# A change to a kernel

A Trainium2 kernel in raw Bass. Each change is traced through the code before it is run; then its result is given, and at the end why.

## The inputs

From the reference program:

~~~python
kernel_name = 'mk_recurrent_d1_jaxref_r4_831326'
_drawn_inputs = setup_inputs
def setup_inputs(seed: int=0):
    np.random.seed(seed)
    _w = jnp.asarray
    def _L0_attn_setup():
        import jax, jax.numpy as jnp
        import numpy as np
        from math import sqrt
        EMBED_DIM = 256
        NUM_HEADS = 16
        HEAD_DIM = EMBED_DIM // NUM_HEADS
        CAUSAL = True
        key = jax.random.key(seed)
        ks = jax.random.split(key, 5)
        B, S, E = (2, 512, EMBED_DIM)
        x = jax.random.normal(ks[0], (B, S, E), dtype=jnp.float32)
        scale = 1.0 / sqrt(E)
        Wq = jax.random.normal(ks[1], (E, E), dtype=jnp.float32) * scale
        Wk = jax.random.normal(ks[2], (E, E), dtype=jnp.float32) * scale
        Wv = jax.random.normal(ks[3], (E, E), dtype=jnp.float32) * scale
        Wo = jax.random.normal(ks[4], (E, E), dtype=jnp.float32) * scale
        return {'x': x, 'Wq': Wq, 'Wk': Wk, 'Wv': Wv, 'Wo': Wo}
    _L0_attn_in = _L0_attn_setup()
    def _L0_ffn_setup():
        import jax, jax.numpy as jnp
        import numpy as np
        DIM = 256
        HIDDEN = 768
        SCALE = 1.0 / 127.0
        def _dequant(w_int, dtype):
            return w_int.astype(dtype) * jnp.asarray(SCALE, dtype)
        key = jax.random.key(seed)
        k_x, k_g, k_u, k_d = jax.random.split(key, 4)
        x = jax.random.normal(k_x, (4, 512, DIM), dtype=jnp.float32)
        w_gate = jax.random.randint(k_g, (HIDDEN, DIM), -127, 128, dtype=jnp.int32)
        w_up = jax.random.randint(k_u, (HIDDEN, DIM), -127, 128, dtype=jnp.int32)
        w_down = jax.random.randint(k_d, (DIM, HIDDEN), -127, 128, dtype=jnp.int32)
        return {'x': x, 'w_gate': w_gate, 'w_up': w_up, 'w_down': w_down}
    _L0_ffn_in = _L0_ffn_setup()
    _d = {'L0_attn_x': _L0_attn_in['x'], 'L0_attn_Wq': _L0_attn_in['Wq'], 'L0_attn_Wk': _L0_attn_in['Wk'], 'L0_attn_Wv': _L0_attn_in['Wv'], 'L0_attn_Wo': _L0_attn_in['Wo'], 'L0_ffn_w_gate': _L0_ffn_in['w_gate'], 'L0_ffn_w_up': _L0_ffn_in['w_up'], 'L0_ffn_w_down': _L0_ffn_in['w_down']}
    _x0 = _d['L0_attn_x']
    _d['L0_attn_x'] = jax.random.normal(jax.random.fold_in(jax.random.key(seed), 1), (16, 512, 256), dtype=_x0.dtype)
    del _x0
    return _d
def setup_inputs(seed=0):
    import zlib
    import numpy as np
    out = dict(_drawn_inputs(seed))
    spreads = {}
    factors = {}
    for name, (base, spread) in spreads.items():
        noise = np.random.default_rng([zlib.crc32(name.encode()), seed]).standard_normal(out[name].shape)
        drawn = base * np.exp(spread * noise) if base else spread * noise
        out[name] = jnp.asarray(drawn.astype(out[name].dtype))
    for name, factor in factors.items():
        out[name] = (out[name] * factor).astype(out[name].dtype)
    return out
~~~

## The kernel

This version passes the check below.

~~~python
import concourse.bass as bass
from concourse import mybir
from contextlib import ExitStack
FP32, F32R, BF16, INT32 = mybir.dt.float32, mybir.dt.float32r, mybir.dt.bfloat16, mybir.dt.int32
ACT = mybir.ActivationFunctionType
ALU = mybir.AluOpType
AX = mybir.AxisListType
P = 128
B, S, E = 16, 512, 256
LOOPS = (B - 3) // 2
H = 16
D = E // H
F = 768
KT = E // P
FT = F // P
TT = S // P
PAIRS = H // 2
HALF = 2 * P
ROWS = 3 * D
STACK = 64
MROW = STACK - 2
VW = D + 1
SCALE_W = 1.0 / 127.0
SCALE_S = 1.0 / D ** 0.5
EPS = 1e-5
MASKED = -3.0e38
SEG = [(0,), (1,), (2, 3)]
COUNT = dict(
    f_tr=KT, f_qk=4, f_v=2, f_gu=2 * FT, f_dn=TT, f_op=TT, f_mt=1, f_sm=44, f_st=48, f_pv=12,
    d_ln=3, d_rs=1, d_rc=2, d_xn=1, d_xh=KT, d_xl=KT, d_qh=4, d_ql=4, d_v=2, d_t=2 * FT, d_a=2 * FT, d_h=2 * FT,
    d_hh=2 * FT, d_hl=2 * FT, d_t2=TT, d_g=TT, d_y=TT, d_fin=TT, d_nmh=1, d_nml=1, d_sm=44, d_ex=48,
    d_mk=12, d_ov=4, d_on=2, d_oh=2, d_ol=2)
def maxima_banks():
    banks = []
    for first in (0, PAIRS // 2):
        for parity in (0, 1):
            for i, together in ((0, 4), (1, 2), (2, 1), (3, 1)):
                for j in range(first, first + PAIRS // 2, together):
                    banks.append((i, parity, range(j, j + together)))
    return banks
MAXIMA = maxima_banks()
def merge(a, b):
    out, ta, tb = [], sum(c for c, _ in a), sum(c for c, _ in b)
    i = j = 0
    ca = cb = 0.0
    while i < len(a) or j < len(b):
        if j >= len(b) or (i < len(a) and ca / ta <= cb / tb):
            ca += a[i][0]
            out.append(a[i])
            i += 1
        else:
            cb += b[j][0]
            out.append(b[j])
            j += 1
    return out
SOFTMAX_ENDS = {6: "od", 8: "or", 9: "ob", 10: "on", 11: "os"}
def attention_units():
    units = []
    for n in range(13):
        if n < 12:
            for c in range(4):
                units.append(((.22, .16, .22)[n % 3], ("st", 0, 4 * n + c)))
        if n:
            units.append(((1.0, .8, 1.0)[(n - 1) % 3], ("pv", 0, n - 1)))
        if n in SOFTMAX_ENDS:
            units.append((0., (SOFTMAX_ENDS[n], 0, 0)))
    return units
def gated(ahead, first, last):
    units = []
    for k in range(first, last):
        units.append((.9, ("gu", ahead, k)))
        if k > 0:
            units.append((0., ("hs", ahead, k - 1)))
    return units
TAIL = 7
def schedule(parity, last=True, current=True, following=True, after_next=True):
    def one(kind, ahead, k, cost=0.):
        return [(cost, (kind, ahead, k))]
    attention = attention_units()
    tail = [(cost, (kind, -1, k)) for cost, (kind, _, k) in attention[-TAIL:]]
    head = merge(tail[:4], gated(0, 9, 11) + one("lb", 1, 0) + gated(0, 11, 12)) + one("tr", 1, 0) + one("tr", 1, 1)
    head += one("hs", 0, 11) + tail[4:] + one("od", -1, 1)
    fill = one("dn", 0, 2, 1.4) + one("or", -1, 1)
    fill += one("qk", 1, 0, 1.3) + one("ob", -1, 1) + one("qk", 1, 1, 1.3) + one("ls", 1, 0) + one("dn", 0, 3, 1.4)
    fill += one("on", -1, 1) + one("qk", 1, 2, 1.3) + one("os", -1, 1) + one("qk", 1, 3, 1.3) + one("ls", 1, 1)
    fill += one("v", 1, 0, 1.3) + one("v", 1, 1, 1.3)
    fill += [u for j in range(TT) for u in one("op", -1, j, .7)] + gated(1, 0, 2) + one("xc", 1, 0)
    maxima = [(.4, ("sm", 1, k)) for k in range(len(MAXIMA))]
    maxima[10:10] = one("ld", 2, 0)
    ffn = gated(1, 2, 6) + one("hs", 1, 5) + one("gu", 1, 6, .9) + one("dn", 1, 0, 1.4) + one("dn", 1, 1, 1.4) + one("hs", 1, 6)
    fill += merge(maxima, ffn) + one("gu", 1, 7, .9) + one("mt", 1, 0) + gated(1, 8, 9) + one("la", 2, 0)
    units, n = [], FIRST_BANK[parity]
    for _, u in head + merge(attention[:-TAIL], fill):
        bank = None
        if u[0] in RELEASED:
            bank = n % RING
            n += 1
        if {-1: last, 0: current, 1: following, 2: after_next}[u[1]]:
            units.append((*u, bank))
    return units
RELEASED = dict(tr="d_xl", qk="d_ql", v="d_v", gu="d_h", dn="d_g", op="d_y", mt="d_nml", sm="d_sm", st="d_ex")
RING = 7
TURNS = sum(COUNT[f"f_{kind}"] for kind in RELEASED)
FIRST_BANK = (0, TURNS % RING)
def build(nc, x, wqT, wkT, wvT, woT, wgT, wuT, wdT, out, scratch_qk, scratch_o, scratch_r):
    with ExitStack() as ctx:
        def sb(name, shape, dt=FP32):
            return ctx.enter_context(nc.sbuf_tensor(name, shape, dt))
        def bank(name):
            return ctx.enter_context(nc.psum_tensor(name, [P, 512], FP32))
        def sem(name):
            return ctx.enter_context(nc.semaphore(name))
        W = {w: [sb(f"w{w}_{part}", [P, k, n]) for part in ("hi", "lo")]
             for w, k, n in (("k", KT, E), ("q", KT, E), ("v", KT, E), ("g", KT, F), ("u", KT, F), ("d", FT, E), ("o", KT, E))}
        X = [sb(f"x{i}", [P, TT, E]) for i in range(2)]
        XIN = sb("x_in", [P, TT, E])
        XN = sb("xn", [P, TT, E])
        STATS = sb("stats", [P, TT, 6])
        MV = sb("mv", [P, TT, 2])
        VAR = sb("var", [P, TT])
        RSTD = sb("rstd", [P, TT])
        MINUS_HALF = sb("minus_half", [P, TT])
        XT = [sb(f"xt_{part}", [P, KT, S]) for part in ("hi", "lo")]
        QKP = [sb(f"qk_{part}", [P, 2, S]) for part in ("hi", "lo")]
        QS = [sb(f"q_stack{i}", [P, PAIRS, S]) for i in range(2)]
        KS = [sb(f"k_stack{i}", [P, PAIRS, S]) for i in range(2)]
        V = [sb(f"v{i}", [P, TT, H, VW]) for i in range(2)]
        MX = sb("row_max", [P, 64])
        NM = [sb(f"neg_max_{part}", [64, P]) for part in ("hi", "lo")]
        PR = sb("probs", [P, 2, 4, 512])
        O = sb("o", [P, 2, S])
        OC = sb("o_compact", [P, S])
        SUMS = sb("sums", [64, 64])
        RSUMS = sb("sum_reciprocals", [64, 64])
        RDEN = sb("o_reciprocals", [P, S])
        OT = [sb(f"o_{part}", [P, KT, S]) for part in ("hi", "lo")]
        T = sb("tanh", [P, 2, HALF])
        HF = sb("h", [P, 2, HALF])
        HT = [sb(f"h_{part}", [P, FT, HALF]) for part in ("hi", "lo")]
        T2 = sb("tanh_out", [P, E])
        GATES = sb("gates", [P, 2, TT, E])
        G = [GATES[:, i, :, :] for i in range(2)]
        Y = sb("y", [P, 2, E])
        LOW = sb("low_parts", [P, 4])
        LOW1 = sb("low_parts_all", [1, 1])
        FLAG = sb("low_parts_used", [1, 1], INT32)
        IDF = sb("identity", [P, P])
        IDB = sb("identity_bf16", [P, P], BF16)
        MASK = sb("causal_mask", [P, 4, P], BF16)
        ZERO = sb("zeros", [P, 512], BF16)
        BANKS = [bank(f"bank{i}") for i in range(RING)]
        PVB = bank("values")
        sems = {name: sem(name) for name in COUNT}
        s_flag = sem("s_flag")
        s_const, s_fixed, s_passed = sem("s_const"), sem("s_fixed"), sem("s_passed")
        s_w = {w: sem(f"s_w{w}") for w in W}
        c_wf, c_wh, c_wl = sem("c_wf"), sem("c_wh"), sem("c_wl")
        s_xc, s_sum, s_rst = sem("s_xc"), sem("s_sum"), sem("s_rst")
        s_x, s_out, s_m = sem("s_x"), sem("s_out"), sem("s_m")
        s_qkst = [sem(f"s_qkst{i}") for i in range(2)]
        s_stack = [sem(f"s_stack{i}") for i in range(2)]
        s_ost = [sem(f"s_ost{i}") for i in range(2)]
        s_oc = [sem(f"s_oc{i}") for i in range(2)]
        def r(ap):
            return ap.bitcast(F32R)
        def nth(name, beta, k):
            return beta * COUNT[name] + k + 1
        def wait(e, s, value, apart=False):
            if isinstance(value, int) and value <= 0:
                return
            e.wait_ge(s, value)
            if (apart or e is nc.sync) and not isinstance(value, int):
                e.sem_inc(s_passed, 1)
        def after(e, name, beta, k, apart=False):
            wait(e, sems[name], nth(name, beta, k), apart)
        def signal(ins, name):
            ins.then_inc(sems[name], 1)
        def parts_product(dst, lhs, rhs, start, stop, parts=((0, 0), (0, 1), (1, 0))):
            for j, (a, b) in enumerate(parts):
                last = nc.tensor.matmul(dst, r(lhs[a]), r(rhs[b]), start=start and j == 0,
                                        stop=stop and j == len(parts) - 1)
            return last
        def weights_split(e, beta, w):
            if isinstance(beta, int) and beta == 0:
                wait(e, c_wl, ORDER.index(w) + 1)
        short = [False]
        def u_ld(en, e, beta, par, k, bank, prev):
            if en == "sp":
                after(e, "d_xn", beta - 1, 0)
                wait(e, s_xc, 16 * beta)
                e.dma_start(XIN[:], x[beta].rearrange("(t p) e -> p t e", p=P)).then_inc(s_x, 16)
        def u_xc(en, e, beta, par, k, bank, prev):
            if en == "sp":
                wait(e, s_out, 32 * (beta - 1))
                wait(e, s_x, 16 * (beta + 1))
                e.dma_start(X[par][:], XIN[:]).then_inc(s_xc, 16)
        def u_la(en, e, beta, par, k, bank, prev):
            if en == "dve":
                wait(e, s_x, 16 * (beta + 1))
                for t in range(TT):
                    last = e.bn_stats(STATS[:, t, :], XIN[:, t, :])
                signal(last, "d_ln")
                after(e, "d_ln", beta, 0, apart=True)
                for t in range(TT):
                    last = e.bn_aggr(MV[:, t, :], STATS[:, t, :])
                signal(last, "d_ln")
                after(e, "d_ln", beta, 1)
                signal(e.tensor_scalar_add(VAR[:], MV[:, :, 1], EPS), "d_ln")
            elif en == "pool":
                after(e, "d_ln", beta, 2)
                signal(e.tensor_tensor(RSTD[:], VAR[:], MINUS_HALF[:], ALU.pow), "d_rs")
        def u_lb(en, e, beta, par, k, bank, prev):
            if en == "dve":
                after(e, "d_rs", beta, 0)
                after(e, "f_tr", beta - 1, KT - 1)
                for t in range(TT):
                    last = e.tensor_scalar(XN[:, t, :], XIN[:, t, :], MV[:, t, 0:1], RSTD[:, t:t + 1],
                                           ALU.subtract, ALU.mult)
                signal(last, "d_xn")
        def u_tr(en, e, beta, par, k, bank, prev):
            if en == "pe":
                after(e, "d_xn", beta, 0)
                prev(e)
                for t in range(TT):
                    last = e.transpose(bank[:, t * P:(t + 1) * P], XN[:, t, k * P:(k + 1) * P], IDF[:])
                signal(last, "f_tr")
            elif en == "act":
                after(e, "f_tr", beta, k)
                signal(e.activation(r(XT[0][:, k, :]), bank[:], ACT.Copy), "d_xh")
            elif en == "dve":
                after(e, "d_xh", beta, k)
                signal(e.tensor_tensor(r(XT[1][:, k, :]), bank[:], XT[0][:, k, :], ALU.subtract), "d_xl")
        def u_qk(en, e, beta, par, k, bank, prev):
            w, m, slot = "kqkq"[k], k // 2, k % 2
            if en == "pe":
                after(e, "d_xl", beta, KT - 1)
                weights_split(e, beta, w)
                prev(e)
                for t in range(KT):
                    last = parts_product(bank[:], [part[:, t, m * P:(m + 1) * P] for part in W[w]],
                                         [part[:, t, :] for part in XT], t == 0, t == KT - 1)
                signal(last, "f_qk")
            elif en == "act":
                after(e, "f_qk", beta, k)
                wait(e, s_qkst[slot], 64 * beta + 32 * m)
                signal(e.activation(r(QKP[0][:, slot, :]), bank[:], ACT.Copy), "d_qh")
            elif en == "dve":
                after(e, "d_qh", beta, k)
                signal(e.tensor_tensor(r(QKP[1][:, slot, :]), bank[:], QKP[0][:, slot, :], ALU.subtract), "d_ql")
            elif en == "sp":
                wait(e, s_stack[m], 192 * beta)
                after(e, "d_ql", beta, k)
                for part in range(2):
                    e.dma_start(scratch_qk[slot, part, m * P:(m + 1) * P, :], QKP[part][:, slot, :])\
                     .then_inc(s_qkst[slot], 16)
        def u_ls(en, e, beta, par, k, bank, prev):
            if en == "sp":
                for slot in range(2):
                    wait(e, s_qkst[slot], 64 * beta + 32 * (k + 1))
                half = slice(k * PAIRS // 2, (k + 1) * PAIRS // 2)
                for which, stack, order in ((0, KS[par], (0, 0, 1)), (1, QS[par], (0, 1, 0))):
                    for slot, part in enumerate(order):
                        rows = scratch_qk[which, part].rearrange("(pair parity d) s -> parity d pair s", parity=2, d=D)
                        for parity in range(2):
                            at = 64 * parity + D * slot
                            e.dma_start(stack[at:at + D, half, :], rows[parity][:, half, :]).then_inc(s_stack[k], 16)
        def u_v(en, e, beta, par, k, bank, prev):
            if en == "pe":
                weights_split(e, beta, "v")
                prev(e)
                for j in range(2):
                    t = 2 * k + j
                    for kt in range(KT):
                        last = parts_product(bank[:, j * E:(j + 1) * E], [part[:, kt, t * P:(t + 1) * P] for part in XT],
                                             [part[:, kt, :] for part in W["v"]], kt == 0, kt == KT - 1)
                signal(last, "f_v")
            elif en == "act":
                after(e, "f_v", beta, k)
                for j in range(2):
                    last = e.activation(V[par][:, 2 * k + j, :, 0:D],
                                        bank[:, j * E:(j + 1) * E].rearrange("p (h d) -> p h d", d=D), ACT.Copy)
                signal(last, "d_v")
        def u_gu(en, e, beta, par, k, bank, prev):
            half, f = divmod(k, FT)
            slot = k % 2
            if en == "pe":
                weights_split(e, beta, "u")
                prev(e)
                for j, w in enumerate("gu"):
                    for kt in range(KT):
                        last = parts_product(bank[:, j * HALF:(j + 1) * HALF],
                                             [part[:, kt, f * P:(f + 1) * P] for part in W[w]],
                                             [part[:, kt, half * HALF:(half + 1) * HALF] for part in XT],
                                             kt == 0, kt == KT - 1, ((0, 0), (0, 1), (1, 0))[:2 if short[0] else 3])
                signal(last, "f_gu")
            elif en == "act":
                after(e, "f_gu", beta, k)
                after(e, "d_h", beta, k - 2)
                signal(e.activation(T[:, slot, :], bank[:, 0:HALF], ACT.Tanh, scale=0.5 * SCALE_W), "d_t")
            elif en == "dve":
                after(e, "d_t", beta, k)
                signal(e.scalar_tensor_tensor(out=T[:, slot, :], in0=T[:, slot, :], scalar=1.0, in1=bank[:, 0:HALF],
                                              op0=ALU.add, op1=ALU.mult), "d_a")
                after(e, "d_a", beta, k)
                after(e, "d_hl", beta, k - 2)
                signal(e.scalar_tensor_tensor(out=HF[:, slot, :], in0=bank[:, HALF:2 * HALF],
                                              scalar=0.5 * SCALE_W * SCALE_W, in1=T[:, slot, :],
                                              op0=ALU.mult, op1=ALU.mult), "d_h")
        def u_hs(en, e, beta, par, k, bank, prev):
            f, slot = k % FT, k % 2
            if en == "act":
                if k == FT:
                    after(e, "f_dn", beta, 1)
                after(e, "d_h", beta, k)
                signal(e.activation(r(HT[0][:, f, :]), HF[:, slot, :], ACT.Copy), "d_hh")
            elif en == "pool":
                after(e, "d_hh", beta, k)
                signal(e.tensor_tensor(r(HT[1][:, f, :]), HF[:, slot, :], HT[0][:, f, :], ALU.subtract), "d_hl")
        def u_dn(en, e, beta, par, k, bank, prev):
            half, j = divmod(k, 2)
            if en == "pe":
                after(e, "d_hl", beta, half * FT + FT - 1)
                weights_split(e, beta, "d")
                prev(e)
                for f in range(FT):
                    last = parts_product(bank[:, 0:E], [part[:, f, j * P:(j + 1) * P] for part in HT],
                                         [part[:, f, :] for part in W["d"]], f == 0, f == FT - 1,
                                         ((0, 0), (1, 0), (0, 1))[:2 if short[0] else 3])
                signal(last, "f_dn")
            elif en == "act":
                after(e, "f_dn", beta, k)
                after(e, "d_g", beta, k - 1)
                signal(e.activation(T2[:], bank[:, 0:E], ACT.Tanh, scale=0.5 * SCALE_W), "d_t2")
            elif en == "dve":
                after(e, "d_t2", beta, k)
                signal(e.scalar_tensor_tensor(out=G[par][:, k, :], in0=T2[:], scalar=1.0, in1=bank[:, 0:E],
                                              op0=ALU.add, op1=ALU.mult), "d_g")
        def u_sm(en, e, beta, par, k, bank, prev):
            i, parity, pairs = MAXIMA[k]
            keys, n = P * (i + 1), len(pairs)
            low = 64 * parity
            scores = bank[:, 0:n * keys].rearrange("p (n t) -> p n t", n=n)
            if en == "pe":
                if k % (len(MAXIMA) // 2) == 0:
                    wait(e, s_stack[2 * k // len(MAXIMA)], 192 * (beta + 1))
                prev(e)
                for j, pair in enumerate(pairs):
                    nc.tensor.matmul(scores[:, j, :], r(QS[par][low:low + MROW, pair, i * P:(i + 1) * P]),
                                     r(KS[par][low:low + MROW, pair, 0:keys]), start=j == 0, stop=False,
                                     skip_group_check=True)
                last = nc.tensor.matmul(scores[:, :, i * P:keys], IDB[:], MASK[:, 0:n, :], start=False, stop=True,
                                        skip_group_check=True)
                signal(last, "f_sm")
            elif en == "dve":
                after(e, "f_sm", beta, k)
                at = parity * 32 + pairs[0] * 4 + i
                signal(e.tensor_reduce(MX[:, at:at + 4 * (n - 1) + 1:4], scores, axis=AX.X, op=ALU.max), "d_sm")
        def u_mt(en, e, beta, par, k, bank, prev):
            if en == "pe":
                prev(e)
                after(e, "d_sm", beta, len(MAXIMA) - 1, apart=True)
                signal(e.transpose(bank[0:64, 0:P], MX[:], IDF[:]), "f_mt")
            elif en == "act":
                after(e, "f_mt", beta, 0)
                wait(e, s_m, 64 * beta)
                signal(e.activation(r(NM[0][:]), bank[0:64, 0:P], ACT.Copy, scale=-1.0), "d_nmh")
            elif en == "dve":
                after(e, "d_nmh", beta, 0)
                signal(e.scalar_tensor_tensor(out=r(NM[1][:]), in0=bank[0:64, 0:P], scalar=-1.0, in1=NM[0][:],
                                              op0=ALU.mult, op1=ALU.subtract), "d_nml")
            elif en == "sp":
                after(e, "d_nml", beta, 0)
                for parity in range(2):
                    for part in range(2):
                        row = 64 * parity + MROW + part
                        e.dma_start(QS[par][row:row + 1, :, :].rearrange("o a (i s) -> o (a i) s", i=TT),
                                    NM[part][32 * parity:32 * parity + 32, :]).then_inc(s_m, 16)
        def segment_offsets(seg):
            at = 0
            for j in SEG[seg]:
                yield j, at, S - j * P
                at += S - j * P
        def u_st(en, e, beta, par, k, bank, prev):
            g, rest = divmod(k, 12)
            seg, c = divmod(rest, 4)
            n = 3 * g + seg
            head = 4 * g + c
            low, pair = 64 * (head % 2), head // 2
            width = sum(w for _, _, w in segment_offsets(seg))
            if en == "pe":
                if k == 0:
                    wait(e, s_m, 64 * (beta + 1))
                prev(e)
                for j, at, w in segment_offsets(seg):
                    last = nc.tensor.matmul(bank[:, at:at + w], r(KS[par][low:low + STACK, pair, j * P:(j + 1) * P]),
                                            r(QS[par][low:low + STACK, pair, j * P:S]), start=True, stop=True)
                signal(last, "f_st")
            elif en == "act":
                if c == 0:
                    after(e, "f_pv", beta, n - 2)
                after(e, "f_st", beta, k)
                signal(e.activation(PR[:, n % 2, c, 0:width], bank[:, 0:width], ACT.Exp, scale=SCALE_S), "d_ex")
            elif en == "pool" and c == 3:
                after(e, "d_ex", beta, k, apart=True)
                tiles = len(SEG[seg])
                diag = PR[:, n % 2, :, :].rearrange("p c (b s) -> p c b s", s=HALF)[:, :, 0:tiles, 0:P]
                signal(e.affine_select(out=diag, in_=diag, compare_op=ALU.is_ge, fill=0.0, base=0,
                                       pattern=[[0, 4], [0, tiles], [1, P]], channel_multiplier=-1), "d_mk")
        def u_pv(en, e, beta, par, k, bank, prev):
            g, seg = divmod(k, 3)
            if en == "pe":
                if k == 0:
                    after(e, "d_v", beta, 1)
                if seg == 0:
                    after(e, "d_ov", beta, g - 1)
                after(e, "d_mk", beta, k)
                for j, at, w in segment_offsets(seg):
                    for c in range(4):
                        last = nc.tensor.matmul(PVB[32 * c:32 * c + VW, j * P:S], V[par][:, j, 4 * g + c, :],
                                                PR[:, k % 2, c, at:at + w], start=j == 0, stop=j == TT - 1)
                signal(last, "f_pv")
            elif en == "act" and seg == 2:
                wait(e, s_ost[g % 2], 32 * beta + 16 * (g // 2))
                after(e, "f_pv", beta, k)
                signal(e.activation(O[:, g % 2, :], PVB[:], ACT.Copy), "d_ov")
            elif en == "sp" and seg == 2:
                wait(e, s_oc[g // 2], 32 * beta)
                after(e, "d_ov", beta, g)
                e.dma_start(scratch_o[g * P:(g + 1) * P, :], O[:, g % 2, :]).then_inc(s_ost[g % 2], 16)
        def heads8(k):
            return scratch_o[k * 2 * P:(k + 1) * 2 * P, :].rearrange("(h r) s -> h r s", r=32)
        def u_od(en, e, beta, par, k, bank, prev):
            if en == "sp":
                for m in range(2):
                    wait(e, s_ost[m], 32 * beta + 16 * (k + 1))
                after(e, "d_ol", beta, k - 1)
                e.dma_start(SUMS[:], heads8(k)[:, D, :].rearrange("h (a s) -> h a s", s=64)).then_inc(s_sum, 16)
                e.dma_start(OC[:], heads8(k)[:, 0:D, :]).then_inc(s_oc[k], 16)
        def u_or(en, e, beta, par, k, bank, prev):
            if en == "dve":
                wait(e, s_sum, 32 * beta + 16 * (k + 1))
                signal(e.reciprocal(RSUMS[:], SUMS[:]), "d_rc")
            elif en == "sp":
                after(e, "d_rc", beta, k)
                e.dma_start(scratch_r[k].rearrange("h (a s) -> (h a) s", s=64), RSUMS[:]).then_inc(s_rst, 16)
        def u_ob(en, e, beta, par, k, bank, prev):
            if en == "sp":
                wait(e, s_rst, 32 * beta + 16 * (k + 1))
                e.dma_start(RDEN[:], scratch_r[k].rearrange("h (o s) -> h o s", o=1).to_broadcast([8, D, S])).then_inc(s_oc[k], 16)
        def u_on(en, e, beta, par, k, bank, prev):
            if en == "pool":
                wait(e, s_oc[k], 32 * (beta + 1))
                signal(e.tensor_tensor(OC[:], OC[:], RDEN[:], ALU.mult), "d_on")
        def u_os(en, e, beta, par, k, bank, prev):
            if en == "act":
                after(e, "d_on", beta, k)
                signal(e.activation(r(OT[0][:, k, :]), OC[:], ACT.Copy), "d_oh")
            elif en == "dve":
                after(e, "d_oh", beta, k)
                signal(e.tensor_tensor(r(OT[1][:, k, :]), OC[:], OT[0][:, k, :], ALU.subtract), "d_ol")
        def u_op(en, e, beta, par, k, bank, prev):
            if en == "pe":
                after(e, "d_ol", beta, 1)
                prev(e)
                for kt in range(KT):
                    last = parts_product(bank[:, 0:E], [part[:, kt, k * P:(k + 1) * P] for part in OT],
                                         [part[:, kt, :] for part in W["o"]], kt == 0, kt == KT - 1)
                signal(last, "f_op")
            elif en == "dve":
                after(e, "f_op", beta, k)
                after(e, "d_fin", beta, max(k - 2, -1))
                signal(e.scalar_tensor_tensor(out=Y[:, k % 2, :], in0=bank[:, 0:E], scalar=0.5 * SCALE_W, in1=G[par][:, k, :],
                                              op0=ALU.mult, op1=ALU.mult), "d_y")
            elif en == "pool":
                after(e, "d_y", beta, k)
                if k == 0:
                    wait(e, s_xc, 16 * (beta + 1))
                signal(e.tensor_tensor(X[par][:, k, :], Y[:, k % 2, :], X[par][:, k, :], ALU.add), "d_fin")
            elif en == "sp" and k % 2:
                after(e, "d_fin", beta, k)
                e.dma_start(out[beta].rearrange("(t p) e -> p t e", p=P)[:, k - 1:k + 1, :],
                            X[par][:, k - 1:k + 1, :]).then_inc(s_out, 16)
        def u_wt(en, e, beta, par, k, bank, prev):
            w, src, stage, free = WEIGHTS[k]
            if en == "sp":
                wait(e, c_wl, free)
                dst = stage if src.dtype == FP32 else stage.bitcast(INT32)
                e.dma_start(dst.rearrange("p (t n) -> p t n", t=src.shape[0] // P),
                            src.rearrange("(t p) n -> p t n", p=P)).then_inc(s_w[w], 16)
            elif en == "act":
                if src.dtype == FP32:
                    e.wait_ge(s_w[w], 16)
                else:
                    e.wait_ge(c_wf, "gud".index(w) + 1)
                e.activation(r(W[w][0][:]).rearrange("p t n -> p (t n)"), stage, ACT.Copy).then_inc(c_wh, 1)
            elif en == "dve":
                e.wait_ge(s_w[w], 16)
                if src.dtype != FP32:
                    e.tensor_copy(stage, stage.bitcast(INT32)).then_inc(c_wf, 1)
                e.wait_ge(c_wh, k + 1)
                e.tensor_tensor(r(W[w][1][:]).rearrange("p t n -> p (t n)"), stage,
                                W[w][0][:].rearrange("p t n -> p (t n)"), ALU.subtract).then_inc(c_wl, 1)
        def u_fl(en, e, beta, par, k, bank, prev):
            if en == "dve":
                e.wait_ge(c_wl, len(W))
                for i, w in enumerate("gud"):
                    e.tensor_reduce(LOW[:, i:i + 1], W[w][1][:].rearrange("p t n -> p (t n)"), axis=AX.X, op=ALU.max,
                                    apply_absolute_value=True).then_inc(s_flag, 1)
                e.wait_ge(s_flag, 3)
                e.tensor_reduce(LOW[:, 3:4], LOW[:, 0:3], axis=AX.X, op=ALU.max).then_inc(s_flag, 1)
                e.wait_ge(s_flag, 5)
                e.tensor_reduce(LOW1[:], bank[0:1, 0:P], axis=AX.X, op=ALU.max).then_inc(s_flag, 1)
                e.wait_ge(s_flag, 6)
                e.tensor_scalar(FLAG[:], LOW1[:], 0.0, None, ALU.is_gt).then_inc(s_flag, 1)
            elif en == "pe":
                e.wait_ge(s_flag, 4)
                e.transpose(bank[0:1, 0:P], LOW[:, 3:4], IDF[:]).then_inc(s_flag, 1)
        UNIT = dict(wt=u_wt, ld=u_ld, la=u_la, lb=u_lb, tr=u_tr, qk=u_qk, ls=u_ls, v=u_v, gu=u_gu, hs=u_hs, dn=u_dn, sm=u_sm,
                    mt=u_mt, st=u_st, pv=u_pv, od=u_od, ob=u_ob, on=u_on, os=u_os, op=u_op, xc=u_xc)
        UNIT["or"] = u_or
        def step(en, e, b, parity, units, users):
            for kind, ahead, k, n in units:
                def prev(e, n=n):
                    if n in users:
                        last, last_ahead, last_k = users[n]
                        after(e, RELEASED[last], b + last_ahead, last_k)
                UNIT[kind](en, e, b + ahead, (parity + ahead) % 2, k, None if n is None else BANKS[n], prev)
                if n is not None:
                    users[n] = (kind, ahead, k)
            return {n: (kind, ahead - 1, k) for n, (kind, ahead, k) in users.items()}
        stage_p = PR[:].rearrange("p a b c -> p (a b c)")
        stage_g = GATES[:].rearrange("p a t e -> p (a t e)")
        WEIGHTS = [
            ("k", wkT, stage_p[:, 0:512], 0), ("q", wqT, stage_p[:, 512:1024], 0), ("v", wvT, stage_p[:, 1024:1536], 0),
            ("g", wgT, stage_p[:, 1536:3072], 0), ("u", wuT, stage_g[:, 0:1536], 0),
            ("o", woT, stage_p[:, 3072:3584], 0), ("d", wdT, stage_p[:, 0:1536], 3)]
        ORDER = [w for w, *_ in WEIGHTS]
        def first_step(en, e):
            if en != "pool":
                for k in ((0, 1, 2, 3, 4, 5) if en == "sp" else (0, 1, 2)):
                    u_wt(en, e, 0, 0, k, None, None)
            if en in ("act", "sp"):
                e.wait_ge(s_const, 14)
            units = schedule(1, last=False, current=False)
            at = {(kind, k): i for i, (kind, _, k, _) in enumerate(units)}
            cut, cut2 = at["v", 0], at["sm", 0]
            users = step(en, e, -1, 1, units[:cut], {})
            for k in (3, 4):
                if en != "sp":
                    u_wt(en, e, 0, 0, k, None, None)
            users = {n: (kind, ahead + 1, k) for n, (kind, ahead, k) in users.items()}
            users = step(en, e, -1, 1, units[cut:cut2], users)
            for k in (5, 6):
                if en != "sp" or k == 6:
                    u_wt(en, e, 0, 0, k, None, None)
            users = {n: (kind, ahead + 1, k) for n, (kind, ahead, k) in users.items()}
            return step(en, e, -1, 1, units[cut2:], users)
        def later_steps(en, e, users):
            users = step(en, e, 0, 0, schedule(0, last=False), users)
            with e.Fori(0, LOOPS) as pair:
                b = 2 * pair + 1
                after_one = step(en, e, b, 1, schedule(1), dict(users))
                step(en, e, b + 1, 0, schedule(0), after_one)
            for b in range(2 * LOOPS + 1, B + 1):
                ends = schedule(b % 2, current=b < B, following=b + 1 < B, after_next=b + 2 < B)
                users = step(en, e, b, b % 2, ends, users)
        def run(en, e):
            if en in ("sp", "dve", "pool"):
                for kind in ("ld", "la"):
                    UNIT[kind](en, e, 0, 0, 0, None, None)
            users = first_step(en, e)
            if en in ("act", "sp"):
                wait(e, c_wl, len(W))
            u_fl(en, e, 0, 0, 0, PVB, None)
            if en != "pe":
                later_steps(en, e, users)
                return
            e.wait_ge(s_const, 14)
            e.wait_ge(s_flag, 7)
            large = e.value_load(FLAG[0:1, 0:1], min_val=0, max_val=1)
            with e.If(large):
                short[0] = False
                later_steps(en, e, dict(users))
            with e.Else():
                short[0] = True
                later_steps(en, e, dict(users))
        block = ctx.enter_context(nc.Block())
        @block.gpsimd
        def _(e):
            e.memset(IDF[:], 0.0).then_inc(s_const, 1)
            e.memset(IDB[:], 0.0).then_inc(s_const, 1)
            e.memset(MASK[:], 0.0).then_inc(s_const, 1)
            e.memset(ZERO[:], 0.0).then_inc(s_const, 1)
            e.memset(MINUS_HALF[:], -0.5).then_inc(s_const, 1)
            e.wait_ge(s_const, 5)
            for m in (IDF, IDB):
                e.affine_select(out=m[:], in_=m[:], compare_op=ALU.not_equal, fill=1.0, base=0,
                                pattern=[[-1, P]], channel_multiplier=1).then_inc(s_const, 1)
            e.affine_select(out=MASK[:], in_=MASK[:], compare_op=ALU.is_ge, fill=MASKED, base=0,
                            pattern=[[0, 4], [-1, P]], channel_multiplier=1).then_inc(s_const, 1)
            for stack in KS:
                e.memset(stack[:], 1.0).then_inc(s_const, 1)
            for stack in QS:
                e.memset(stack[:], 0.0).then_inc(s_const, 1)
            for v in V:
                e.memset(v[:], 1.0).then_inc(s_const, 1)
            run("pool", e)
        @block.sync
        def _(e):
            run("sp", e)
            e.wait_ge(s_out, 32 * B)
        @block.scalar
        def _(e):
            run("act", e)
        @block.vector
        def _(e):
            run("dve", e)
        @block.tensor
        def _(e):
            e.wait_ge(s_const, 8)
            nc.tensor.matmul(PVB[:], ZERO[:, 0:P], ZERO[:], start=True, stop=True).then_inc(s_fixed, 1)
            run("pe", e)
_IN = [("x", "L0_attn_x"), ("wqT", "L0_attn_Wq"), ("wkT", "L0_attn_Wk"), ("wvT", "L0_attn_Wv"), ("woT", "L0_attn_Wo"),
       ("wgT", "L0_ffn_w_gate"), ("wuT", "L0_ffn_w_up"), ("wdT", "L0_ffn_w_down")]
def kernel(**inputs):
    import numpy as np
    import concourse.bacc as bacc
    from concourse.bass_utils import run_bass_kernel_spmd
    nc = bacc.Bacc("TRN2", target_bir_lowering=False, num_devices=1, dynamic_dma_scratch_size=1024)
    arrays, args = {}, []
    for name, source in _IN:
        a = np.asarray(inputs[source])
        a = np.ascontiguousarray(a if name == "x" else a.T)
        arrays[name] = a
        args.append(nc.dram_tensor(name, a.shape, mybir.dt.from_np(a.dtype), kind="ExternalInput").ap())
    out = nc.dram_tensor("out", [B, S, E], FP32, kind="ExternalOutput").ap()
    scratch_qk = nc.dram_tensor("scratch_qk", [2, 2, E, S], FP32).ap()
    scratch_o = nc.dram_tensor("scratch_o", [H * 32, S], FP32).ap()
    scratch_r = nc.dram_tensor("scratch_r", [KT, 8, S], FP32).ap()
    build(nc, *args, out, scratch_qk, scratch_o, scratch_r)
    r = run_bass_kernel_spmd(nc, [arrays], core_ids=[0])
    return r.results[0]["out"]
~~~

## The check

Each version is built for the chip and then run in the instruction-level simulator with its race detector on. The run must end, and the outputs must be finite and agree with the reference within bounds. A version can fail by a data race, a semaphore race, a deadlock, NaN or inf, wrong values, a read of memory that it has not written, or a refusal by the build. The simulator fills memory that was never written with NaN and refuses most reads of bytes that still belong to an earlier tile.

## Change 1, to the kernel above

~~~diff
--- before.py
+++ after.py
@@ -78,7 +78,7 @@
         return [(cost, (kind, ahead, k))]
     attention = attention_units()
     tail = [(cost, (kind, -1, k)) for cost, (kind, _, k) in attention[-TAIL:]]
-    head = merge(tail[:4], gated(0, 9, 11) + one("lb", 1, 0) + gated(0, 11, 12)) + one("tr", 1, 0) + one("tr", 1, 1)
+    head = one("lb", 1, 0) + merge(tail[:4], gated(0, 9, 12)) + one("tr", 1, 0) + one("tr", 1, 1)
     head += one("hs", 0, 11) + tail[4:] + one("od", -1, 1)
     fill = one("dn", 0, 2, 1.4) + one("or", -1, 1)
     fill += one("qk", 1, 0, 1.3) + one("ob", -1, 1) + one("qk", 1, 1, 1.3) + one("ls", 1, 0) + one("dn", 0, 3, 1.4)
@@ -86,9 +86,9 @@
     fill += one("v", 1, 0, 1.3) + one("v", 1, 1, 1.3)
     fill += [u for j in range(TT) for u in one("op", -1, j, .7)] + gated(1, 0, 2) + one("xc", 1, 0)
     maxima = [(.4, ("sm", 1, k)) for k in range(len(MAXIMA))]
-    maxima[10:10] = one("ld", 2, 0)
+    maxima[4:4] = one("ld", 2, 0)
     ffn = gated(1, 2, 6) + one("hs", 1, 5) + one("gu", 1, 6, .9) + one("dn", 1, 0, 1.4) + one("dn", 1, 1, 1.4) + one("hs", 1, 6)
-    fill += merge(maxima, ffn) + one("gu", 1, 7, .9) + one("mt", 1, 0) + gated(1, 8, 9) + one("la", 2, 0)
+    fill += merge(maxima, ffn) + one("la", 2, 0) + one("gu", 1, 7, .9) + one("mt", 1, 0) + gated(1, 8, 9)
     units, n = [], FIRST_BANK[parity]
     for _, u in head + merge(attention[:-TAIL], fill):
         bank = None
@@ -501,21 +501,22 @@
                 e.tensor_tensor(r(W[w][1][:]).rearrange("p t n -> p (t n)"), stage,
                                 W[w][0][:].rearrange("p t n -> p (t n)"), ALU.subtract).then_inc(c_wl, 1)
         def u_fl(en, e, beta, par, k, bank, prev):
-            if en == "dve":
+            if en == "dve" and k == 0:
                 e.wait_ge(c_wl, len(W))
                 for i, w in enumerate("gud"):
                     e.tensor_reduce(LOW[:, i:i + 1], W[w][1][:].rearrange("p t n -> p (t n)"), axis=AX.X, op=ALU.max,
                                     apply_absolute_value=True).then_inc(s_flag, 1)
                 e.wait_ge(s_flag, 3)
                 e.tensor_reduce(LOW[:, 3:4], LOW[:, 0:3], axis=AX.X, op=ALU.max).then_inc(s_flag, 1)
+            elif en == "dve":
                 e.wait_ge(s_flag, 5)
                 e.tensor_reduce(LOW1[:], bank[0:1, 0:P], axis=AX.X, op=ALU.max).then_inc(s_flag, 1)
                 e.wait_ge(s_flag, 6)
                 e.tensor_scalar(FLAG[:], LOW1[:], 0.0, None, ALU.is_gt).then_inc(s_flag, 1)
-            elif en == "pe":
+            elif en == "pe" and k == 1:
                 e.wait_ge(s_flag, 4)
                 e.transpose(bank[0:1, 0:P], LOW[:, 3:4], IDF[:]).then_inc(s_flag, 1)
-        UNIT = dict(wt=u_wt, ld=u_ld, la=u_la, lb=u_lb, tr=u_tr, qk=u_qk, ls=u_ls, v=u_v, gu=u_gu, hs=u_hs, dn=u_dn, sm=u_sm,
+        UNIT = dict(wt=u_wt, ld=u_ld, la=u_la, lb=u_lb, tr=u_tr, qk=u_qk, ls=u_ls, v=u_v, gu=u_gu, hs=u_hs, fl=u_fl, dn=u_dn, sm=u_sm,
                     mt=u_mt, st=u_st, pv=u_pv, od=u_od, ob=u_ob, on=u_on, os=u_os, op=u_op, xc=u_xc)
         UNIT["or"] = u_or
         def step(en, e, b, parity, units, users):
@@ -536,25 +537,37 @@
             ("o", woT, stage_p[:, 3072:3584], 0), ("d", wdT, stage_p[:, 0:1536], 3)]
         ORDER = [w for w, *_ in WEIGHTS]
         def first_step(en, e):
-            if en != "pool":
-                for k in ((0, 1, 2, 3, 4, 5) if en == "sp" else (0, 1, 2)):
-                    u_wt(en, e, 0, 0, k, None, None)
-            if en in ("act", "sp"):
-                e.wait_ge(s_const, 14)
-            units = schedule(1, last=False, current=False)
+            for kind in ("ld", "la", "lb"):
+                UNIT[kind](en, e, 0, 0, 0, None, None)
+            if en == "pool":
+                for v in V:
+                    e.memset(v[:], 1.0).then_inc(s_const, 1)
+                for stack in KS:
+                    e.memset(stack[:], 1.0).then_inc(s_const, 1)
+                for stack in QS:
+                    e.memset(stack[:], 0.0).then_inc(s_const, 1)
+            for k in ((0, 1, 2, 3, 4, 5) if en == "sp" else (0, 1, 2)):
+                u_wt(en, e, 0, 0, k, None, None)
+            units = [u for u in schedule(1, last=False, current=False) if u[0] != "lb"]
             at = {(kind, k): i for i, (kind, _, k, _) in enumerate(units)}
-            cut, cut2 = at["v", 0], at["sm", 0]
-            users = step(en, e, -1, 1, units[:cut], {})
-            for k in (3, 4):
-                if en != "sp":
-                    u_wt(en, e, 0, 0, k, None, None)
-            users = {n: (kind, ahead + 1, k) for n, (kind, ahead, k) in users.items()}
-            users = step(en, e, -1, 1, units[cut:cut2], users)
-            for k in (5, 6):
-                if en != "sp" or k == 6:
-                    u_wt(en, e, 0, 0, k, None, None)
-            users = {n: (kind, ahead + 1, k) for n, (kind, ahead, k) in users.items()}
-            return step(en, e, -1, 1, units[cut2:], users)
+            before = {at["v", 0]: ("wt", (3, 4)), at["sm", 12]: ("wt", (5, 6)), at["dn", 1]: ("fl", (0,))}
+            users, start = {}, 0
+            for i in sorted(before):
+                users = step(en, e, -1, 1, units[start:i], users)
+                users = {n: (kind, ahead + 1, k) for n, (kind, ahead, k) in users.items()}
+                if i == at["v", 0]:
+                    if en in ("act", "sp"):
+                        e.wait_ge(s_const, 14)
+                    if en == "sp":
+                        u_wt(en, e, 0, 0, 6, None, None)
+                kind, ks = before[i]
+                for k in ks:
+                    if en != "sp":
+                        UNIT[kind](en, e, 0, 0, k, None, None)
+                start = i
+            users = step(en, e, -1, 1, units[start:], users)
+            u_fl(en, e, 0, 0, 1, PVB, None)
+            return users
         def later_steps(en, e, users):
             users = step(en, e, 0, 0, schedule(0, last=False), users)
             with e.Fori(0, LOOPS) as pair:
@@ -565,13 +578,9 @@
                 ends = schedule(b % 2, current=b < B, following=b + 1 < B, after_next=b + 2 < B)
                 users = step(en, e, b, b % 2, ends, users)
         def run(en, e):
-            if en in ("sp", "dve", "pool"):
-                for kind in ("ld", "la"):
-                    UNIT[kind](en, e, 0, 0, 0, None, None)
             users = first_step(en, e)
             if en in ("act", "sp"):
                 wait(e, c_wl, len(W))
-            u_fl(en, e, 0, 0, 0, PVB, None)
             if en != "pe":
                 later_steps(en, e, users)
                 return
@@ -598,12 +607,6 @@
                                 pattern=[[-1, P]], channel_multiplier=1).then_inc(s_const, 1)
             e.affine_select(out=MASK[:], in_=MASK[:], compare_op=ALU.is_ge, fill=MASKED, base=0,
                             pattern=[[0, 4], [-1, P]], channel_multiplier=1).then_inc(s_const, 1)
-            for stack in KS:
-                e.memset(stack[:], 1.0).then_inc(s_const, 1)
-            for stack in QS:
-                e.memset(stack[:], 0.0).then_inc(s_const, 1)
-            for v in V:
-                e.memset(v[:], 1.0).then_inc(s_const, 1)
             run("pool", e)
         @block.sync
         def _(e):
~~~

### Trace

1. Hunks in order.
   - `head`: `lb 1` moves to the front. It touches XN, XIN, MV and RSTD.
   - `maxima[4:4]`: `ld 2` moves from index 10 to index 4. It touches XIN, s_x and the d_xn/s_xc waits.
   - `fill`: `la 2` moves ahead of `gu 7`, `mt` and `gu 8`. It touches STATS, MV, VAR, RSTD, d_ln and d_rs.
   - `u_fl`: split by `k` into 0 (reductions of W lo) and 1 (transpose into PVB, FLAG). It touches LOW, LOW1 and s_flag.
   - `UNIT`: gains `fl`.
   - `first_step`: `ld`, `la`, `lb` first, then the V, KS and QS memsets on Pool. The weight units are placed anew, and the `s_const` 14 wait moves to the `v 0` cut.
   - `run`: drops the initial `ld`/`la` and the `u_fl` call.
   - The gpsimd block drops the ten-line region with the KS, QS and V memsets.

2. Does the earlier `lb` overwrite XN while it is still transposed? `after(e, "f_tr", beta - 1, KT - 1)` at beta=5 waits for 4*2+1+1 = 10, which counts both transposes of batch 4. Those belong to the previous step. RSTD for batch 5 comes with `after(e, "d_rs", beta, 0)`, value 6, from the previous step's `la 2`. The value waits are sufficient, and every producer sits earlier in the common unit list.

3. Can the `ld` at index 4 overwrite XIN early? In step b it loads batch b+2. It waits for d_xn of b+1, produced by the `lb` at the head, and for `s_xc` at 16*(b+2). That total is reached only when the copies of batches 0..b+1 are done. `xc 1` is in `fill` before the maxima, so the SP queue has issued it first. For b=-1, `ld` of batch 1 waits for d_xn value 1 and s_xc 16; both arise from the start-up. Those two waits cover the readers of XIN.

4. `la 2` follows `ld 2` in the list and waits `s_x` at 16*(beta+1). MV is read by the previous `lb`, whose d_xn `ld 2` waits for before the load that this `s_x` wait counts, and Pool's write of RSTD waits for d_ln number 3 of the new batch, which VectorE issues after that `lb`. The bank turns do not change: neither `lb`, `ld` nor `la` is in RELEASED, and `gated(0, 9, 12)` produces gu9, hs8, gu10, hs9, gu11, hs10 as before. No bank accounting changes.

5. `u_fl`. VectorE k=0 waits `c_wl` 7. Its units 5 and 6 are run at `sm 12`, and `dn 1` falls near the end of the merged maxima/FFN run, so all seven have been issued. s_flag gets 3 increments, then 4; PE with k=1 waits for 4 and makes 5; VectorE k=1 waits 5, makes 6, waits 6, makes 7. PE waits 7 before the value load. PVB is not used by any other unit of the first step, since attention ahead 0 is excluded by `current=False` and its tail, ahead -1, by `last=False`; PE's own start-up matmul is earlier on that queue. The split gives the same chain of values.

6. Weight staging. ORDER is k, q, v, g, u, o, d. Units 0..2 precede `qk`; 3 and 4 precede `v 0`, so `gu` (c_wl 5) can proceed. SP loads `d` into stage_p 0:1536 after c_wl 3, when slices 0:512, 512:1024 and 1024:1536 have been split. VectorE has passed units 0..2 before any unit of the schedule, so that wait ends. Units 5 and 6 at `sm 12` precede `dn 0`, which needs c_wl 7. On Pool `u_wt` has no branch, so removing the `en != "pool"` guard emits nothing.

7. `lb` in `first_step`: f_tr value is -1*2+1+1 = 0, skipped. MINUS_HALF was written before Pool's own `e.wait_ge(s_const, 5)`, hence before the pow. The filter removes the scheduled copy, so d_xn is incremented once for batch 0.

8. The removed waits need a list. Before the change ACT and SP held `e.wait_ge(s_const, 14)` before every unit of the schedule. Now the wait is executed only at `if i == at["v", 0]`, after `step(en, e, -1, 1, units[start:i], users)`. Which units lie in that slice? With ahead 1 and 2 only: tr 0, tr 1, qk 0, qk 1, ls 0, qk 2, qk 3, ls 1. The fill has `ls` 0 and 1 before `v`.

9. So on SP, `u_ls` is issued ahead of the wait. Its par is (1+1)%2 = 0, and `e.dma_start(stack[at:at + D, half, :], ...)` writes KS[0] and QS[0], partitions 0..47 and 64..111, pairs 0..3 and then 4..7. The Pool memsets `e.memset(stack[:], 1.0)` and `e.memset(stack[:], 0.0)` write all of those bytes.

10. Could another chain order them? `ls` waits for `s_qkst[slot]` at 32 and 64. Those come from the scratch DMAs, which wait for d_ql (VectorE), from d_qh (ACT), from f_qk (PE), which waits for d_xl and c_wl. Back from there stand f_tr, d_xn and d_rs. d_rs is signalled by the Pool pow, which stands before the memsets on Pool, so it says nothing of their completion. PE holds only `s_const` 8, reached by the first five memsets and three selects. The weight chain uses s_w, c_wf, c_wh and c_wl, none from Pool. The first Pool increment after the memsets, other than s_const, is in `la` of batch 1 or `hs`, both past `ls 1`. SP's `wait(e, s_stack[m], 192 * beta)` is 0 and skipped.

11. Hence nothing orders the 12 stack DMAs of batch 0 against the memsets of KS[0] and QS[0]. As the Trainium skill states in the architecture overview, engines run in parallel and are synchronised only through semaphores. If a memset landed last, the q/k rows would become 1.0 or 0.0. In time the memsets probably end before the loads, but that is only timing.

12. V is different: ACT writes `V[par][:, 2 * k + j, :, 0:D]` at `v 0`, after its s_const 14 wait, so V is covered. KS[1] and QS[1] are loaded one step later, after SP's wait, also covered.

13. Deadlock check: Pool runs the memsets with no wait, so 14 is reached; SP's unit 6 waits for c_wl 3, whose producers do not need SP's later work. No cycle appears.

14. Weighing: the rotations in the steady schedule, the flag split and the weight placement hold. The fault is the s_const 14 wait standing behind `ls 0` and `ls 1`, which is present on every schedule. The forecast is a reported data race on KS[0]/QS[0] between Pool memsets and SP's stack DMAs; wrong values are only a secondary possibility if the timing went the other way.

Verdict before the run: it fails with a data race (chance of passing: 6 in 100).

### Result

The version failed with a data race.

~~~text
RaceCondition: Single-core race (core 0)
WRITE(k_stack0) without proper synchronization with prior op WRITE(k_stack0) which is Pool instruction #17, but this WRITE is only synchronized with Pool instructions through #14. The current op is SDMA packets on HWDGE queue of SP (qSPDynamicHW) engines 0,1,2,3,4,5,6,7,8,9,10,11,12,13,14,15 (#11 on engine 0).
Prior Instruction I-71 :  PL Memset out=[dt.float32@k_stack0_set:[[4096, 128], [1, 4096]]] mode=Const constant=1065353216  update:S[s_const]++1
Current Instruction I-655 :  SP DMACopy wait:S[s_qkst1]>=32 out=[dt.float32@k_stack0_set:[[4096, 16], [512, 4], [1, 512]]] in=[dt.float32@scratch_qk_set:[[512, 16], [16384, 4], [1, 512]]] queue=qSPDynamicHW mode=Copy oob_is_err=True cce_op=AluOpType.bypass single_packet=False ant_dge_precooked=True  update:S[s_stack0]+=16
~~~

## Trying a fix

Steps 8 to 11 found this fault. Memset I-71 is Pool #17, the fill of k_stack0 with 1.0; I-655 is SP's ls 0 load, adding to s_stack0. It knows Pool only through #14. SP's s_const 14 wait must precede the scheduled units; ACT's may stay.

~~~diff
--- before.py
+++ after.py
@@ -553,9 +553,11 @@
             before = {at["v", 0]: ("wt", (3, 4)), at["sm", 12]: ("wt", (5, 6)), at["dn", 1]: ("fl", (0,))}
             users, start = {}, 0
+            if en == "sp":
+                e.wait_ge(s_const, 14)
             for i in sorted(before):
                 users = step(en, e, -1, 1, units[start:i], users)
                 users = {n: (kind, ahead + 1, k) for n, (kind, ahead, k) in users.items()}
                 if i == at["v", 0]:
-                    if en in ("act", "sp"):
+                    if en == "act":
                         e.wait_ge(s_const, 14)
                     if en == "sp":
~~~

All 14 increments now precede every stack load on SP, so both stacks of both parities are covered, and PE inherits that order through s_stack. ACT still waits before writing V. Pool's path to its memsets needs only the first x load and VectorE's statistics, both issued earlier, so no cycle arises. The remaining risk is a second fault in the moved lb, ld, la or flag units; their waits appear to hold. Chance of passing: 88 in 100.

The patched version passed the check.

The passing run confirms that the missing order on SP was the only fault the check met; the version was not run on a chip. The moved wait is a cure, since it counts all 14 completions before any stack load. It also holds back the `scratch_qk` stores of `qk 0` and `qk 1`, which touch no memset buffer. A cut at `ls 0` would leave those free to overlap the memsets.

## Why change 1 failed

Two writes to the same bytes by different engines need a semaphore chain between them. The rule is in the Trainium skill's architecture overview: engines run in parallel and order only through semaphores. Before the change, SP's `e.wait_ge(s_const, 14)` stood ahead of the whole schedule. A chip is exposed too: a late memset would overwrite loaded q or k rows. How often that would happen was not run.

The trace in hindsight. The forecast was right. Steps 8 to 10 decided it and hold: the slice before the cut contains `ls 0` and `ls 1`, and the chain back to Pool ends at the pow. The message confirms this for KS[0]; QS[0] has the same gap but is not named.

Step 1 is false in "drops the ten-line region": the last hunk deletes six lines. Step 11 is false in "the 12 stack DMAs of batch 0": each `u_ls` call issues 2 x 3 x 2 = 12, and both calls are ahead of the wait, so there are 24. Step 13 is false in "Pool runs the memsets with no wait": the six moved memsets stand behind the pow's wait for `d_ln`. VectorE reaches that increment without needing Pool, so the finding of no deadlock stands.

The patched version keeps the reordered schedule, the flag split and the weight placement. Its pass agrees with steps 2 to 7 on these parts, as far as the simulator shows.

To carry over. When start-up memsets move on one engine or another engine's wait for them moves, list every unit issued before the new wait and check whether any reads or writes those buffers without another chain from the memsets. A chain that reaches the memset engine only at an instruction before the memsets does not cover them.
